# Seeding the candidate-gate PSUM bank with its bias from ScalarE in the column scan

A Trainium2 kernel in raw Bass, reviewed for correctness before it was run.

## The reference

~~~python
import numpy as np
import jax
import jax.numpy as jnp
def _softmax(x, axis=-1):
    return jax.nn.softmax(x, axis=axis)
def _gelu(x):
    return jax.nn.gelu(x, approximate=True)
def _silu(x):
    return jax.nn.silu(x)
def _sigmoid(x):
    return jax.nn.sigmoid(x)
def _layernorm(x, axis=-1, eps=1e-05):
    m = jnp.mean(x, axis=axis, keepdims=True)
    v = jnp.var(x, axis=axis, keepdims=True)
    return (x - m) / jnp.sqrt(v + eps)
def _scatter_add(tgt, idx, src, axis=0):
    return tgt.at[idx].add(src)
def _segment_sum(src, seg, n):
    return jax.ops.segment_sum(src, seg, n)
kernel_name = 'mk_conv_preact_d4_conv_nchw32_r4_dac04b'
def setup_inputs(seed: int=0):
    np.random.seed(seed)
    _w = jnp.asarray
    def _rec_inputs():
        import jax
        import jax.numpy as jnp
        _gk = jax.random.key(seed)
        x = -0.000125 + 0.9999 * jax.random.normal(jax.random.fold_in(_gk, 1), (16, 32, 64, 64), jnp.float32)
        return x
    x = _rec_inputs()
    def _L0_conv_setup():
        import jax, jax.numpy as jnp
        import numpy as np
        from jax import lax
        STRIDE = (1, 1)
        PADDING = (1, 1)
        DILATION = (1, 1)
        GROUPS = 1
        key = jax.random.key(seed)
        k1, k2, k3 = jax.random.split(key, 3)
        x = jax.random.normal(k1, (16, 32, 64, 64), dtype=jnp.float32)
        weight = jax.random.normal(k2, (32, 32, 3, 3), dtype=jnp.float32)
        bias = jax.random.normal(k3, (32,), dtype=jnp.float32)
        return {'x': x, 'weight': weight, 'bias': bias}
    _L0_conv_all = _L0_conv_setup()
    _L0_conv_in = {k: v for k, v in _L0_conv_all.items() if k in ('weight', 'bias')}
    del _L0_conv_all
    def _L1_conv_setup():
        import jax, jax.numpy as jnp
        import numpy as np
        import math
        STATE_SIZE = 32
        def _cell(prev_col, cur_col, weight_ih, bias_ih, weight_hh, bias_hh):
            C = cur_col.shape[-1]
            pad = jnp.pad(prev_col, ((0, 0), (1, 1), (0, 0)))
            x = jnp.concatenate([pad[:, :-2], pad[:, 1:-1], pad[:, 2:]], axis=-1)
            i_vals = jnp.einsum('bhk,ok->bho', x, weight_ih) + bias_ih
            h_vals = jnp.einsum('bhc,oc->bho', cur_col, weight_hh) + bias_hh
            r_i, z_i, n_i = jnp.split(i_vals, 3, axis=-1)
            r_h, z_h, n_h = jnp.split(h_vals, 3, axis=-1)
            r = jax.nn.sigmoid(r_i + r_h)
            z = jax.nn.sigmoid(z_i + z_h)
            n = jnp.tanh(n_i + r * n_h)
            return n * z + cur_col * (1.0 - z)
        key = jax.random.key(seed)
        k1, k2, k3, k4, k5 = jax.random.split(key, 5)
        B, C, H, W = (8, STATE_SIZE, 128, 128)
        std = 1.0 / math.sqrt(C)
        states = jax.random.normal(k1, (B, C, H, W), dtype=jnp.float32)
        weight_ih = jax.random.uniform(k2, (3 * C, 3 * C), minval=-std, maxval=std, dtype=jnp.float32)
        bias_ih = jax.random.uniform(k3, (3 * C,), minval=-std, maxval=std, dtype=jnp.float32)
        weight_hh = jax.random.uniform(k4, (3 * C, C), minval=-std, maxval=std, dtype=jnp.float32)
        bias_hh = jax.random.uniform(k5, (3 * C,), minval=-std, maxval=std, dtype=jnp.float32)
        return {'states': states, 'weight_ih': weight_ih, 'bias_ih': bias_ih, 'weight_hh': weight_hh, 'bias_hh': bias_hh}
    _L1_conv_all = _L1_conv_setup()
    _L1_conv_in = {k: v for k, v in _L1_conv_all.items() if k in ('weight_ih', 'bias_ih', 'weight_hh', 'bias_hh')}
    del _L1_conv_all
    def _L2_conv_setup():
        import jax, jax.numpy as jnp
        import numpy as np
        IN_CH, OUT_CH = (32, 32)
        MODES1, MODES2 = (16, 16)
        SCALE = 1.0 / (IN_CH * OUT_CH)
        key = jax.random.key(seed)
        k1, k2, k3 = jax.random.split(key, 3)
        x = jax.random.normal(k1, (16, IN_CH, 64, 64), dtype=jnp.float32)
        w_real = SCALE * jax.random.uniform(k2, (IN_CH, OUT_CH, MODES1, MODES2), dtype=jnp.float32)
        w_imag = SCALE * jax.random.uniform(k3, (IN_CH, OUT_CH, MODES1, MODES2), dtype=jnp.float32)
        return {'x': x, 'w_real': w_real, 'w_imag': w_imag}
    _L2_conv_all = _L2_conv_setup()
    _L2_conv_in = {k: v for k, v in _L2_conv_all.items() if k in ('w_real', 'w_imag')}
    del _L2_conv_all
    def _L3_conv_setup():
        import jax, jax.numpy as jnp
        import numpy as np
        DIMS = (64, 64)
        key = jax.random.key(seed)
        k1, k2, k3, k4 = jax.random.split(key, 4)
        B, CIN, COUT = (8, 32, 32)
        H, W = DIMS
        WF = W // 2 + 1
        x = jax.random.normal(k1, (B, CIN, H, W), dtype=jnp.float32)
        kernel_re = jax.random.normal(k2, (COUT, CIN, H, WF), dtype=jnp.float32) * 0.05
        kernel_im = jax.random.normal(k3, (COUT, CIN, H, WF), dtype=jnp.float32) * 0.05
        bias = jax.random.normal(k4, (COUT, 1, 1), dtype=jnp.float32) * 0.01
        return {'x': x, 'kernel_re': kernel_re, 'kernel_im': kernel_im, 'bias': bias}
    _L3_conv_all = _L3_conv_setup()
    _L3_conv_in = {k: v for k, v in _L3_conv_all.items() if k in ('kernel_re', 'kernel_im', 'bias')}
    del _L3_conv_all
    return {'x': x, 'L0_conv_weight': _L0_conv_in['weight'], 'L0_conv_bias': _L0_conv_in['bias'], 'L1_conv_weight_ih': _L1_conv_in['weight_ih'], 'L1_conv_bias_ih': _L1_conv_in['bias_ih'], 'L1_conv_weight_hh': _L1_conv_in['weight_hh'], 'L1_conv_bias_hh': _L1_conv_in['bias_hh'], 'L2_conv_w_real': _L2_conv_in['w_real'], 'L2_conv_w_imag': _L2_conv_in['w_imag'], 'L3_conv_kernel_re': _L3_conv_in['kernel_re'], 'L3_conv_kernel_im': _L3_conv_in['kernel_im'], 'L3_conv_bias': _L3_conv_in['bias']}
def reference(x, L0_conv_weight, L0_conv_bias, L1_conv_weight_ih, L1_conv_bias_ih, L1_conv_weight_hh, L1_conv_bias_hh, L2_conv_w_real, L2_conv_w_imag, L3_conv_kernel_re, L3_conv_kernel_im, L3_conv_bias):
    import jax
    import jax.numpy as jnp
    def _L0_conv_ref(x, weight, bias):
        import jax, jax.numpy as jnp
        import numpy as np
        from jax import lax
        STRIDE = (1, 1)
        PADDING = (1, 1)
        DILATION = (1, 1)
        GROUPS = 1
        y = lax.conv_general_dilated(x, weight, window_strides=STRIDE, padding=[(PADDING[0], PADDING[0]), (PADDING[1], PADDING[1])], rhs_dilation=DILATION, dimension_numbers=('NCHW', 'OIHW', 'NCHW'), feature_group_count=GROUPS)
        return y + bias[None, :, None, None]
    def _L1_conv_ref(states, weight_ih, bias_ih, weight_hh, bias_hh):
        import jax, jax.numpy as jnp
        import numpy as np
        import math
        STATE_SIZE = 32
        def _cell(prev_col, cur_col, weight_ih, bias_ih, weight_hh, bias_hh):
            C = cur_col.shape[-1]
            pad = jnp.pad(prev_col, ((0, 0), (1, 1), (0, 0)))
            x = jnp.concatenate([pad[:, :-2], pad[:, 1:-1], pad[:, 2:]], axis=-1)
            i_vals = jnp.einsum('bhk,ok->bho', x, weight_ih) + bias_ih
            h_vals = jnp.einsum('bhc,oc->bho', cur_col, weight_hh) + bias_hh
            r_i, z_i, n_i = jnp.split(i_vals, 3, axis=-1)
            r_h, z_h, n_h = jnp.split(h_vals, 3, axis=-1)
            r = jax.nn.sigmoid(r_i + r_h)
            z = jax.nn.sigmoid(z_i + z_h)
            n = jnp.tanh(n_i + r * n_h)
            return n * z + cur_col * (1.0 - z)
        s = jnp.transpose(states, (3, 0, 2, 1))
        def step(carry, cur_col):
            new_col = _cell(carry, cur_col, weight_ih, bias_ih, weight_hh, bias_hh)
            return (new_col, new_col)
        col0 = s[0]
        _, cols = jax.lax.scan(step, col0, s[1:])
        out = jnp.concatenate([col0[None], cols], axis=0)
        return jnp.transpose(out, (1, 3, 2, 0))
    def _L2_conv_ref(x, w_real, w_imag):
        import jax, jax.numpy as jnp
        import numpy as np
        IN_CH, OUT_CH = (32, 32)
        MODES1, MODES2 = (16, 16)
        SCALE = 1.0 / (IN_CH * OUT_CH)
        B, Ci, H, W = x.shape
        Co, m1, m2 = (w_real.shape[1], w_real.shape[2], w_real.shape[3])
        weights = (w_real + 1j * w_imag).astype(jnp.complex64)
        x_hat = jnp.fft.rfft2(x)
        x_hat_m = x_hat[:, :, :m1, :m2]
        out_m = jnp.einsum('bikl,iokl->bokl', x_hat_m, weights)
        out_hat = jnp.zeros((B, Co, H, W // 2 + 1), dtype=jnp.complex64)
        out_hat = out_hat.at[:, :, :m1, :m2].set(out_m)
        return jnp.fft.irfft2(out_hat, s=(H, W))
    def _L3_conv_ref(x, kernel_re, kernel_im, bias):
        import jax, jax.numpy as jnp
        import numpy as np
        DIMS = (64, 64)
        kernel = kernel_re + 1j * kernel_im
        x_ = jnp.fft.rfftn(x, s=DIMS).astype(kernel.dtype)
        y_ = jnp.einsum('oihw,bihw->bohw', kernel, x_)
        y = jnp.fft.irfftn(y_, s=DIMS)
        return y + bias
    def _gn(v, G=16, eps=1e-05):
        B_, C_, H_, W_ = v.shape
        g = v.reshape(B_, G, C_ // G, H_, W_)
        m = jnp.mean(g, axis=(2, 3, 4), keepdims=True)
        s = jnp.var(g, axis=(2, 3, 4), keepdims=True)
        return ((g - m) / jnp.sqrt(s + eps)).reshape(v.shape)
    def _ln_c(v, eps=1e-06):
        m = jnp.mean(v, axis=1, keepdims=True)
        s = jnp.var(v, axis=1, keepdims=True)
        return (v - m) / jnp.sqrt(s + eps)
    def _ln_t(v, eps=1e-05):
        m = jnp.mean(v, axis=-1, keepdims=True)
        s = jnp.var(v, axis=-1, keepdims=True)
        return (v - m) / jnp.sqrt(s + eps)
    def _to_tokens(v):
        B_, C_, H_, W_ = v.shape
        return v.reshape(B_, C_, H_ * W_).transpose(0, 2, 1)
    def _from_tokens(t, like):
        B_, C_, H_, W_ = like.shape
        return t.transpose(0, 2, 1).reshape(B_, C_, H_, W_)
    x = x + _L0_conv_ref(_gn(x), L0_conv_weight, L0_conv_bias)
    x = x + _L1_conv_ref(_gn(x), L1_conv_weight_ih, L1_conv_bias_ih, L1_conv_weight_hh, L1_conv_bias_hh)
    x = x + _L2_conv_ref(_gn(x), L2_conv_w_real, L2_conv_w_imag)
    x = x + _L3_conv_ref(_gn(x), L3_conv_kernel_re, L3_conv_kernel_im, L3_conv_bias)
    return x
_drawn_inputs = setup_inputs
def setup_inputs(seed=0):
    import zlib
    import numpy as np
    out = dict(_drawn_inputs(seed))
    spreads = {}
    factors = {'L1_conv_weight_ih': 3.629,
     'L1_conv_bias_ih': 8.0,
     'L1_conv_weight_hh': 4.705,
     'L1_conv_bias_hh': 8.0,
     'L2_conv_w_real': 64.0,
     'L2_conv_w_imag': 64.0,
     'L3_conv_kernel_re': 3.511,
     'L3_conv_kernel_im': 3.521,
     'L3_conv_bias': 64.0}
    for name, (base, spread) in spreads.items():
        noise = np.random.default_rng([zlib.crc32(name.encode()), seed]).standard_normal(out[name].shape)
        drawn = base * np.exp(spread * noise) if base else spread * noise
        out[name] = jnp.asarray(drawn.astype(out[name].dtype))
    for name, factor in factors.items():
        out[name] = (out[name] * factor).astype(out[name].dtype)
    return out
~~~

## The kernel before

This version passed the check below.

Parts that the change does not touch are left out, as marked.

~~~python
import numpy as np
import concourse.bass as bass
from concourse import mybir
from contextlib import ExitStack
F32 = mybir.dt.float32
ALU = mybir.AluOpType
ACT = mybir.ActivationFunctionType
B, C, H, W = 16, 32, 64, 64
HM = 4
H4 = H // HM
P = HM * C
ROWS = H4 * W
KW = W // 2
NYQ = W // 2 + 1
PADK = NYQ + 1
MODES = 16
GB = 4
NG = B // GB
TILE = 2 * HM * B
XT = 2 * B
CHUNK_T = 16
CHUNK = CHUNK_T * XT
NCHUNK = 2 * H * 4 // CHUNK_T
PLANES = 3 * HM * B
EPS = 1e-5
WARM_X, WARM_CONV_NORM, WARM_SCAN_END, WARM_OPERAND, WARM_SQUARES, WARM_NORM = 6, 8, 8, 16, 8, 16
# ... lines 27 to 52 left out
KEPT_COLS = dict(ident=P, ih=P, iw=2 * W)
FORWARD_COLS = dict(fw=4 * PADK, fh=2 * H)
def program(nc, x, conv_w, conv_b, scan_wi, scan_wh, scan_b, w2, w3, w9, out_b, group_d, const_d, out):
    ctx = ExitStack()
    with ctx:
        def sem(name):
            return ctx.enter_context(nc.semaphore(name))
        def sb(name, cols):
            return ctx.enter_context(nc.sbuf_tensor(name, [P, cols], F32))
# ... lines 62 to 72 left out
        psum = ctx.enter_context(nc.psum_tensor("psum", [P, 8, 512], F32))
# ... lines 74 to 97 left out
        sc1, sh1 = sm(GB), sm(GB)
        bias_c, bias_o, eps_c = sm(1), sm(1), sm(1)
        bias_s = sm(6)
        PADW = W + 2
        upper = [spec[:, i * H4 * PADW:(i + 1) * H4 * PADW] for i in range(2)]
        lower = [spec[:, (2 + i) * H4 * PADW:(3 + i) * H4 * PADW] for i in range(2)]
        HB = B * H4 // 2
        off = 4 * H4 * PADW
        def scan_buf():
            nonlocal off
            off += HB
            return spec[:, off - HB:off]
        state = [scan_buf() for _ in range(2)]
        upper_e = spec[:, off:off + 4 * HB]
        lower_e = spec[:, off + 4 * HB:off + 8 * HB]
        off += 8 * HB
        def edges_of(h, parity):
            at_ = (2 * parity + h) * HB
            return upper_e[:, at_:at_ + HB], lower_e[:, at_:at_ + HB]
        gr, gz, pre1, pre2, keep, mix = [[scan_buf() for _ in range(2)] for _ in range(6)]
        gn = [psum[:, 4 * h + 2, HB:2 * HB] for h in range(2)]
        bias_z = spec[:, off:off + 4 * C]
        off += 4 * C
        NBR = B // 2 * (H4 + 1)
        straddle_both = spec[:, off:off + 2 * NBR]
        straddle = [straddle_both[:, h * NBR:(h + 1) * NBR] for h in range(2)]
        off += 2 * NBR
        def straddled(h, q, first):
            return straddle[h][q].rearrange("p (b h) -> p b h", h=H4 + 1)[:, :, first:first + H4]
        columns = work[:, 0:B * ROWS]
        stage = work[:, 0:4096]
        by_w = work[:, 4096:8192]
        by_h = work[:, 8192:8192 + C * 4 * PADK]
        w2_m = work[:, 12544:16640]
        diag = [work[:, i * CHUNK_T * PLANES:(i + 1) * CHUNK_T * PLANES] for i in range(3)]
        XS = CHUNK_T * 3 * B
        spare = work[:, 3 * CHUNK_T * PLANES:4 * CHUNK_T * PLANES]
        scaled = [spare[:, i * XS:(i + 1) * XS] for i in range(4)]
        w3_m = [[w2_m[:, 1024 * i + 512 * h:1024 * i + 512 * h + 512] for h in range(2)] for i in range(3)]
        spec9 = conv_m[:, 0:16 * XT]
        l2_scaled = [work[:, 2 * CHUNK_T * PLANES + i * XS:2 * CHUNK_T * PLANES + (i + 1) * XS] for i in range(2)]
        l2_result = [work[:, 7680:8192], spare[:, 5 * CHUNK:6 * CHUNK]]
        l2_gain = [spare[:, CHUNK * i:CHUNK * i + CHUNK] for i in range(4)]
# ... lines 141 to 154 left out
        conv_zeroed, scan_zeroed, pads_zeroed, eps_set = map(sem, ("conv_zeroed", "scan_zeroed", "pads_zeroed", "eps_set"))
        table_in = sem("table_in")
        half0, half1 = sem("half0"), sem("half1")
        carried = sem("carried")
        stat0, stat1 = sem("stat0"), sem("stat1")
        sum0, sum1 = sem("sum0"), sem("sum1")
        dev0, dev1 = sem("dev0"), sem("dev1")
        norm_act, norm_pool = sem("norm_act"), sem("norm_pool")
        conv_done, conv_added = sem("conv_done"), sem("conv_added")
        columns_ready, last_columns = sem("columns_ready"), sem("last_columns")
        bias_spread, bias_turned, bias_written = map(sem, ("bias_spread", "bias_turned", "bias_written"))
        cur_first = [sem(f"cur_first{h}") for h in range(2)]
        cur_in = [sem(f"cur_in{parity}") for parity in range(2)]
        state_ready = [sem(f"state_ready{h}") for h in range(2)]
        sedge_ready = [sem(f"sedge_ready{h}") for h in range(2)]
        h_sum = [sem(f"h_sum{h}") for h in range(2)]
        lower_ready = [sem(f"lower_ready{h}") for h in range(2)]
        straddle_zeroed = sem("straddle_zeroed")
        r_sum, z_sum, n_sum = [[sem(f"{g}_sum{h}") for h in range(2)] for g in "rzn"]
        r_gate, z_gate, n_gate = [[sem(f"{g}_gate{h}") for h in range(2)] for g in "rzn"]
        reset_done = [sem(f"reset_done{h}") for h in range(2)]
        pre_ready = [sem(f"pre_ready{h}") for h in range(2)]
        keep_ready = [sem(f"keep_ready{h}") for h in range(2)]
        mix_ready = [sem(f"mix_ready{h}") for h in range(2)]
        added = [sem(f"added{h}") for h in range(2)]
        staged = [sem(f"staged{q}") for q in range(2)]
        t_done, t_act, t_dve = sem("t_done"), sem("t_act"), sem("t_dve")
        w_done, w_act, w_dve = sem("w_done"), sem("w_act"), sem("w_dve")
        h_done, h_act, h_dve = sem("h_done"), sem("h_act"), sem("h_dve")
        half2 = sem("half2")
        aggregated, stat2, sum2, dev2 = sem("aggregated"), sem("stat2"), sem("sum2"), sem("dev2")
        stat3, sum3, dev3 = sem("stat3"), sem("sum3"), sem("dev3")
        diag_zeroed = sem("diag_zeroed")
        l2_consts, l2_scaled_ready = sem("l2_consts"), sem("l2_scaled_ready")
        l2_spread_act, l2_spread_pool = sem("l2_spread_act"), sem("l2_spread_pool")
        l2_done, l2_moved, l2_turned = sem("l2_done"), sem("l2_moved"), sem("l2_turned")
        l2_both_ready, l2_gain_ready, l2_added = sem("l2_both_ready"), sem("l2_gain_ready"), sem("l2_added")
        mean_col, mirrored, gain_summed = sem("mean_col"), sem("mirrored"), sem("gain_summed")
        scaled_ready, spread_act, spread_pool = sem("scaled_ready"), sem("spread_act"), sem("spread_pool")
        half_mixed, mix_done, y_moved = sem("half_mixed"), sem("mix_done"), sem("y_moved")
        nyq_moved, sym, sym_pool = sem("nyq_moved"), sem("sym"), sem("sym_pool")
        ystaged = sem("ystaged")
        a_done, a_act, a_dve = sem("a_done"), sem("a_act"), sem("a_dve")
# ... lines 198 to 206 left out
        KGN = steps_all(GB)
        EXTRA0 = steps_all(1) + steps_all(GB - 1) - KGN
        STAT3 = 8
        ENERGY = 8.0 / (H * W) ** 2
# ... lines 211 to 252 left out
        STEPS = NCHUNK + 1
# ... lines 254 to 259 left out
        def spread(copy, src, slot, m, *func):
            src = src[C * m:C * m + C, :].rearrange("p (n b) -> p n b", b=B)
            dst = diag[slot][C * m:C * m + C, :].rearrange("p (n q b) -> p n q b", q=HM, b=B)[:, :, m, :]
            return copy(dst, src, *func)
        def symmetrise_step(add, ri, half_b, t_buf, k):
            part = slice(half_b * (B // 2), (half_b + 1) * (B // 2))
            y0 = spec[0:C, 0:H * 4 * XT].rearrange("p (k r q b) -> p k r q b", r=2, q=4, b=B)[:, :, ri, 0, part]
# ... lines 267 to 280 left out
        BY_ACT, BY_DVE = (0, 1, 3, 4, 6, 7), (2, 5)
        T_ORDER = (4, 6, 0, 2, 5, 7, 1, 3)
# ... lines 283 to 288 left out
        def _(sp):
# ... lines 290 to 296 left out
            for hi in range(HM):
                lo, up = max(0, hi - 1), min(HM, hi + 2)
                sp.dma_start(sv[C * hi:C * hi + C, 0:3, C * lo:C * up],
                             scan_wi[:, :, C * (lo - hi + 1):C * (up - hi + 1)]).then_inc(scan_w_in, 16)
                sp.dma_start(sv[C * hi:C * hi + C, 3:5, C * hi:C * hi + C], scan_wh[:, 0:2]).then_inc(scan_w_in, 16)
                sp.dma_start(sv[C * hi:C * hi + C, 6, C * hi:C * hi + C], scan_wh[:, 2]).then_inc(scan_w_in, 16)
            sp.dma_start(sv[P - C:P, 0:3, 0:C], scan_wi[:, :, 2 * C:3 * C]).then_inc(scan_w_in, 16)
            sp.dma_start(sv[0:C, 0:3, P - C:P], scan_wi[:, :, 0:C]).then_inc(scan_w_in, 16)
            sp.dma_start(kept[:, :], const_d[:, 0:sum(KEPT_COLS.values())]).then_inc(const_in, 16)
            sp.dma_start(forward_m, const_d[:, sum(KEPT_COLS.values()):]).then_inc(const_in, 16)
            SIDES = ((upper_e, slice(0, P // 2)), (lower_e, slice(P // 2, P)))
            def first_current(h):
                for e, q in SIDES:
                    sp.dma_start(e[q, 2 * HB + h * HB:2 * HB + (h + 1) * HB],
                                 columns[q, 2 * HB + h * HB:2 * HB + (h + 1) * HB]).then_inc(cur_first[h], 16)
            def current(w, parity):
                for e, q in SIDES:
                    sp.dma_start(e[q, parity * 2 * HB:(parity + 1) * 2 * HB],
                                 columns[q, ds(w * (2 * HB), 2 * HB)]).then_inc(cur_in[parity], 16)
            sp.wait_ge(pads_zeroed, 12)
            sp.wait_ge(columns_ready, B // 2)
# ... lines 318 to 359 left out
        def _(pool):
# ... lines 361 to 364 left out
            for hm in range(HM):
                q = slice(C * hm, C * hm + C)
                pool.dma_start(bias_o[q, :], out_b).then_inc(small_in, 16)
                pool.dma_start(bias_s[q, :], scan_b).then_inc(small_in, 16)
            nc.gpsimd.memset(scan_m[:, :], 0.0).then_inc(scan_zeroed, 1)
            def normalise_parts(j, u, first=False):
                pool.wait_ge(stat0, sc0_ready(None if first else j, u))
                if not (first and u < 2):
# ... lines 373 to 377 left out
                for i, (q, to, of) in enumerate(parts):
# ... lines 379 to 381 left out
                    nc.gpsimd.tensor_scalar(to, of, sc0[j % 2][q, u:u + 1], sh0[j % 2][q, u:u + 1],
                                            ALU.mult, ALU.add).then_inc(norm_pool, 1)
            pool.wait_ge(scan_zeroed, 1)
            pool.wait_ge(pads_zeroed, 12)
# ... lines 386 to 391 left out
            def add_state(h, w):
                col = image[:, h * (B // 2 * ROWS):(h + 1) * (B // 2 * ROWS)] \
                    .rearrange("p (n w) -> p n w", w=W)[:, :, ds(w, 1)]
                nc.gpsimd.tensor_tensor(col, col, state[h].unsqueeze(2), ALU.add).then_inc(added[h], 1)
            def scan_step(h, w):
                pool.wait_ge(mix_ready[h], w)
# ... lines 398 to 464 left out
        def _(pe):
# ... lines 466 to 471 left out
            def in_two(out, stationary, moving):
                for o in (slice(0, P // 2), slice(P // 2, P)):
                    last = mm(out[o], stationary[:, o], moving, start=True, stop=True)
                return last
            def sum0_of(lo, n, need):
                pe.wait_ge(stat0, need)
                mm(psum[:, 7, 2 * lo:2 * (lo + n)], group_m[:, :], mv0[:, 2 * lo:2 * (lo + n)],
                   start=True, stop=True).then_inc(sum0, 1)
            def sum1_of(lo, n, need):
                pe.wait_ge(stat1, need)
                mm(psum[:, 6, 2 * lo:2 * (lo + n)], group_m[:, :], mv1[:, 2 * lo:2 * (lo + n)],
                   start=True, stop=True).then_inc(sum1, 1)
            def conv_group(j, first, last):
                for u in range(GB):
# ... lines 486 to 490 left out
                    for half in range(2):
                        n = 2 * u + half
                        if not (first and n < 4):
                            pe.wait_ge(conv_added, j * 8 + (n - 3))
                        for kx in range(3):
                            for i, rows_ in enumerate(both):
                                o = slice(i * (P // 2), (i + 1) * (P // 2))
                                last_mm = mm(psum[o, n % 4, :], cv[:, kx, o], rows_[:, 8 * half:8 * half + 8, kx:kx + W],
                                             start=kx == 0, stop=kx == 2)
                        last_mm.then_inc(conv_done, 1)
# ... lines 501 to 503 left out
            sum0_of(0, 1, steps_mean(1))
            pe.wait_ge(pads_zeroed, 12)
            keep_warm(WARM_X, upper_e[0:96, 0:HB])
            pe.wait_ge(conv_w_in, 16 * 6)
            sum0_of(1, GB - 1, steps_all(1) + steps_mean(GB - 1))
            conv_group(0, True, False)
            for j in range(1, NG - 1):
                conv_group(j, False, False)
            pe.wait_ge(const_in, 32)
            pe.wait_ge(bias_spread, 4)
            for g in range(4):
                for row in (C, 2 * C):
                    last = mm(psum[row:row + C, 5, P * g:P * g + P], bias_z[:, C * g:C * g + C], cm["ident"],
                              start=True, stop=True)
            last.then_inc(bias_turned, 1)
            conv_group(NG - 1, False, True)
            sum1_of(0, GB - 1, (NG - 1) * KGN + steps_mean(GB - 1))
            keep_warm(WARM_CONV_NORM, group_m)
            sum1_of(GB - 1, 1, (NG - 1) * KGN + steps_all(GB - 1) + steps_mean(1))
            keep_warm(WARM_CONV_NORM, group_m)
            QUARTERS = [slice(C * hm, C * hm + C) for hm in range(HM)]
            def from_state(h, g, starts=False):
                moving = (straddled(h, slice(0, P), 0), state[h], state[h], straddled(h, slice(0, P), 1))
                for hm in (1, 2, 0, 3):
                    last = mm(psum[QUARTERS[hm], 4 * h + g, 0:HB], sv[:, g, QUARTERS[hm]], moving[hm],
                              start=starts, stop=True)
                return last
            def from_column(h, g, parity, stops=False):
                up, lo = edges_of(h, parity)
                for q, e in zip(QUARTERS, (up, up, lo, lo)):
                    last = mm(psum[q, 4 * h + g, 0:HB], sv[:, 3 + g, q], e, start=True, stop=stops)
                return last
            def half_step(h, w, parity, nth):
                if nth is None:
                    pe.wait_ge(cur_first[h], 32)
                else:
                    pe.wait_ge(cur_in[parity], nth * 32)
                    pe.wait_ge(r_gate[h], w - 1)
                    pe.wait_ge(z_gate[h], w - 1)
                    pe.wait_ge(reset_done[h], w - 1)
                from_column(h, 0, parity)
                from_column(h, 1, parity)
                from_column(h, 3, parity, True).then_inc(h_sum[h], 1)
                pe.wait_ge(sedge_ready[h], w)
                pe.wait_ge(lower_ready[h], w)
                from_state(h, 0).then_inc(r_sum[h], 1)
                from_state(h, 2, True).then_inc(n_sum[h], 1)
                from_state(h, 1).then_inc(z_sum[h], 1)
            pe.wait_ge(scan_w_in, 16 * 14)
            pe.wait_ge(bias_written, 2)
            pe.wait_ge(conv_added, 2 * B)
            half_step(0, 1, 1, None)
            pe.wait_ge(stat1, (NG - 1) * KGN + steps_all(GB - 1) + steps_all(1))
            half_step(1, 1, 1, None)
            with pe.Fori(0, (W - 4) // 4) as i:
                for k in range(4):
                    for h in range(2):
                        half_step(h, i * 4 + (k + 2), k % 2, i * 2 + (k // 2 + 1))
            for w in (W - 2, W - 1):
                for h in range(2):
                    half_step(h, w, w % 2, w // 2)
            bw = by_w.rearrange("p (c m e) -> p m c e", m=P, e=2)
            bh = by_h.rearrange("p (b k c e) -> p b e k c", b=GB, c=C, e=2)
            sg = stage.rearrange("p (q h b w) -> p q h b w", q=2, b=2, w=W)
            pe.wait_ge(const_in, 32)
            pe.wait_ge(r_gate[1], W - 1)
            keep_warm(WARM_SCAN_END, cm["ident"])
            for h in range(2):
                pe.wait_ge(z_gate[h], W - 1)
                pe.wait_ge(pre_ready[h], W - 1)
            def transposes(j, first=False):
                for n in range(8):
                    if first and n % 2 == 0 and n < 4:
# ... lines 577 to 586 left out
            def over_w(j, first):
                pe.wait_ge(t_act, j * 6 + 6)
                pe.wait_ge(t_dve, j * 2 + 2)
                for k in range(6):
# ... lines 591 to 600 left out
                    last.then_inc(w_done, 1)
            def over_h(j, last_group=False):
                if last_group:
                    for n in (5, 4):
# ... lines 605 to 609 left out
                if last_group:
                    pe.wait_ge(stat2, NG + 2)
                    mm(psum[:, 7, 0:2 * B], group_m, mv, start=True, stop=True).then_inc(sum2, 1)
                for n in range(8):
                    if last_group:
# ... lines 615 to 681 left out
            def sum_gain(c):
                pe.wait_ge(l2_gain_ready, c + 1)
                if c == 0:
                    pe.wait_ge(mean_col, 4)
                mm(psum[:, 7, :], group_m, l2_gain[c], start=c == 0, stop=c == 3).then_inc(gain_summed, 1)
            pe.wait_ge(w2_in, 16)
            small_product(0)
# ... lines 689 to 699 left out
            pe.wait_ge(stat3, 1)
            mm(psum[:, 5, 0:B], group_m, delta, start=True, stop=True).then_inc(sum3, 1)
            for c in range(1, 4):
                sum_gain(c)
# ... lines 704 to 727 left out
            def back_transposes(j, first):
# ... lines 729 to 736 left out
                for i_, n in enumerate(T_ORDER if first else range(8)):
# ... lines 738 to 745 left out
                    last.then_inc(a_done, 1)
            def back(j, first, last_group=False):
                pe.wait_ge(a_act, j * 6 + 6)
                pe.wait_ge(a_dve, j * 2 + 2)
# ... lines 750 to 776 left out
        def _(act):
            a = nc.scalar.activation
            def deviation(d, v_, lo, n, stat_sem, need, dev_sem):
                act.wait_ge(stat_sem, need)
                a(d[:, lo:lo + n], v_[:, lo:lo + n], ACT.Sqrt, bias=eps_c).then_inc(dev_sem, 1)
            def normalise(j, u, first=False):
                act.wait_ge(stat0, sc0_ready(None if first else j, u))
                if not (first and u < 2):
# ... lines 785 to 820 left out
            deviation(rstd_in0, var0, 1, GB - 1, stat0, steps_all(1) + steps_var(GB - 1), dev0)
            conv_group(0, True, False)
            for j in range(1, NG - 1):
                conv_group(j, False, False)
            act.wait_ge(scan_zeroed, 1)
            act.wait_ge(bias_turned, 1)
            sv = scan_m[:, :].rearrange("p (k m) -> p k m", m=P)
            turned = psum[:, 5, 0:4 * P].rearrange("p (k m) -> p k m", m=P)
            for row, o in ((C, slice(P // 2, P)), (2 * C, slice(0, P // 2))):
                a(sv[row:row + C, 3:7, o], turned[row:row + C, :, o], ACT.Copy).then_inc(bias_written, 1)
            conv_group(NG - 1, False, True)
            before = (NG - 1) * KGN
            deviation(rstd_in1, var1, 0, GB - 1, stat1, before + steps_var(GB - 1), dev1)
            act.wait_ge(stat1, before + steps_all(GB - 1))
            to_columns(NG - 1, (0, 1))
            before += steps_all(GB - 1)
            deviation(rstd_in1, var1, GB - 1, 1, stat1, before + steps_var(1), dev1)
            to_columns(NG - 1, (2,))
            act.wait_ge(stat1, before + steps_all(1))
            to_cols(a, NG - 1, GB - 1, slice(0, W // 2), ACT.Identity, scale=sc1[:, GB - 1:GB],
                    bias=sh1[:, GB - 1:GB]).then_inc(columns_ready, 1)
            ROWS_23 = slice(P // 2, P)
            def state_edges(h, w):
                act.wait_ge(state_ready[h], w + 1)
                a(straddled(h, ROWS_23, 1), state[h][ROWS_23].rearrange("p (b h) -> p b h", h=H4),
                  ACT.Copy).then_inc(sedge_ready[h], 1)
            def reset_gate(h, w):
                act.wait_ge(r_sum[h], w)
                a(gr[h], psum[:, 4 * h, 0:HB], ACT.Sigmoid).then_inc(r_gate[h], 1)
            def update_gate(h, w):
                act.wait_ge(z_sum[h], w)
                a(gz[h], psum[:, 4 * h + 1, 0:HB], ACT.Sigmoid).then_inc(z_gate[h], 1)
            def candidate(h, w):
                act.wait_ge(pre_ready[h], w)
                a(gn[h], pre2[h], ACT.Tanh).then_inc(n_gate[h], 1)
            def scan_step(w):
                reset_gate(0, w)
                update_gate(0, w)
                state_edges(1, w - 1)
                candidate(0, w)
                reset_gate(1, w)
                update_gate(1, w)
                state_edges(0, w)
                candidate(1, w)
            act.wait_ge(straddle_zeroed, 1)
            state_edges(0, 0)
            for w in range(1, 4):
                scan_step(w)
            with act.Fori(1, W // 4) as i:
                for k in range(4):
                    scan_step(i * 4 + k)
            act.wait_ge(added[0], W)
            for i in range(2):
                to_stage(a, 0, 0, ACT.Copy, rows_=slice(8 * i, 8 * i + 8)).then_inc(staged[0], 1)
            act.wait_ge(added[1], W)
            def move_by_w(j):
                for i, n in enumerate(BY_ACT):
                    act.wait_ge(t_done, j * 8 + (n + 1))
                    by_channel(a, by_w, n, ACT.Copy).then_inc(t_act, 1)
            def forward(j, last_group=False):
                for k in range(6):
                    act.wait_ge(w_done, j * 6 + (k + 1))
                    for ri in range(2):
                        to_by_h(a, k, 0, ri, ACT.Copy).then_inc(w_act, 1)
                if not last_group:
                    move_by_w(j + 1)
# ... lines 887 to 890 left out
                for n in (0, 1, 2, 4) if last_group else (0, 1, 2, 4, 6, 8):
                    act.wait_ge(h_done, j * 9 + (n + 1))
                    to_spectrum(a, j, n, ACT.Copy).then_inc(h_act, 1)
            move_by_w(0)
            act.wait_ge(t_done, 8)
            to_stage(a, 1, 1, ACT.Copy).then_inc(staged[1], 1)
            with act.Fori(0, NG - 1) as j:
                forward(j)
            forward(NG - 1, True)
            def last_spectrum(n):
                act.wait_ge(h_done, (NG - 1) * 9 + (n + 1))
                to_spectrum(a, NG - 1, n, ACT.Copy, bank=4).then_inc(h_act, 1)
            def spread_small(c):
                act.wait_ge(l2_scaled_ready, 2 * c + 2)
                if c >= 2:
                    act.wait_ge(l2_done, c - 1)
                for m in (0, 1):
                    spread(a, l2_scaled[c % 2], c % 2, m, ACT.Copy).then_inc(l2_spread_act, 1)
            def move_small(c):
                act.wait_ge(l2_done, c + 1)
                if c >= 2:
                    act.wait_ge(l2_turned, c - 1)
                a(l2_result[c % 2], psum[:, c, :], ACT.Copy).then_inc(l2_moved, 1)
            act.wait_ge(diag_zeroed, 2)
            spread_small(0)
# ... lines 916 to 926 left out
            def move_nyquist(t, ri):
                src = psum[C * t:C * t + C, 4, :].rearrange("p (k r q b) -> p r q k b", k=4, r=2, q=4)
                dst = nyq[0:C, :].rearrange("p (r q k t b) -> p r q k t b", r=2, q=4, k=4, b=B)
                a(dst[:, ri, :, :, t], src[:, ri], ACT.Copy).then_inc(nyq_moved, 1)
            act.wait_ge(diag_zeroed, 3)
            for s_ in range(STEPS):
# ... lines 933 to 935 left out
                for m in (0, 1):
                    spread(a, scaled[s_ % 4], s_ % 3, m, ACT.Copy).then_inc(spread_act, 1)
                if 9 <= s_ < 17:
                    move_nyquist((s_ - 9) // 2, (s_ - 9) % 2)
            def move_transposes(j, order):
                for i, n in enumerate(order):
                    if i in BY_ACT:
                        act.wait_ge(a_done, j * 8 + (i + 1))
                        by_channel(a, by_kh, n, ACT.Copy).then_inc(a_act, 1)
            def move_kh(j):
                for k in range(4):
                    act.wait_ge(b_done, j * 8 + (2 * k + 2))
                    for ri in range(2):
                        to_kw(a, k, 0, ri, ACT.Copy).then_inc(b_act, 1)
            yv = ystage.rearrange("p (n b) -> p n b", b=GB)
            sv_ = spec[:, :].rearrange("p (n b) -> p n b", b=B)
            move_transposes(0, T_ORDER)
            a(yv[:, 0:512], sv_[:, 0:512, GB:2 * GB], ACT.Copy).then_inc(ystaged, 1)
            with act.Fori(0, NG - 1) as j:
                move_kh(j)
# ... lines 956 to 958 left out
        def _(dve):
# ... lines 960 to 1006 left out
            def add_conv(j, u, halves=(0, 1)):
                for half in halves:
                    dve.wait_ge(conv_done, j * 8 + (2 * u + half + 1))
                    part = image[:, ds(j * (GB * ROWS) + (2 * u + half) * 512, 512)]
                    v.scalar_tensor_tensor(out=part, in0=psum[:, (2 * u + half) % 4, :], scalar=bias_c[:, 0:1],
                                           in1=part, op0=ALU.add, op1=ALU.add).then_inc(conv_added, 1)
            def conv_group(j, first, last):
                before1 = chain(norm1, 0, GB, (j - 1) * KGN) if not first else None
                next0 = chain(norm0[(j + 1) % 2], 0, GB, (j + 1) * KGN + EXTRA0) if not last else None
                for u in range(GB):
# ... lines 1017 to 1022 left out
                    if not (first and u == 0):
                        add_conv(j, u - 1)
                        if not (first and u == 1):
                            dve.wait_ge(carried, j * GB + (u - 1))
                        dve.wait_ge(conv_added, j * 8 + 2 * u)
                        v.memset(carrier, 0.0).then_inc(carried, 1)
                        half_stats(bn1, half1, *((j - 1, GB - 1) if u == 0 else (j, u - 1)))
# ... lines 1030 to 1053 left out
                v.memset(lower_e[C * i:C * i + C], float(i)).then_inc(pads_zeroed, 1)
            dve.wait_ge(x_first[0], 16)
            half_stats(bn0, half0, 0, 0)
            one, rest = chain(norm0[0], 0, 1, 0), chain(norm0[0], 1, GB - 1, steps_all(1))
            one[0](2)
            dve.wait_ge(x_first[1], 16)
            half_stats(bn0, half0, 0, 1)
            one[1](1)
            dve.wait_ge(pads_zeroed, 12)
            one[2](1)
            for u in range(2, GB):
                dve.wait_ge(x_first[u], 16)
                half_stats(bn0, half0, 0, u)
            rest[0](8)
            rest[1](2)
            rest[2](2)
            conv_group(0, True, False)
            for j in range(1, NG - 1):
                conv_group(j, False, False)
            dve.wait_ge(small_in, 16 * 8)
            v.memset(straddle_both, 0.0).then_inc(straddle_zeroed, 1)
            v.memset(bias_z, 0.0).then_inc(bias_spread, 1)
            dve.wait_ge(bias_spread, 1)
            v.tensor_copy(bias_z[:, 0:3 * C:C + 1], bias_s[:, 0:3]).then_inc(bias_spread, 1)
            v.tensor_copy(bias_z[:, 3:3 + C + 2:C + 1], bias_s[:, 3:5]).then_inc(bias_spread, 1)
            v.tensor_copy(bias_z[:, 3 * C + 5:3 * C + 6], bias_s[:, 5:6]).then_inc(bias_spread, 1)
            conv_group(NG - 1, False, True)
            three, one = chain(norm1, 0, GB - 1, (NG - 1) * KGN), chain(norm1, GB - 1, 1, (NG - 1) * KGN + steps_all(GB - 1))
            three[0](8 * NG - 2)
            for half in range(2):
                add_conv(NG - 1, GB - 1, (half,))
                dve.wait_ge(conv_added, 2 * B - 1 + half)
                half_stats(bn1, half1, NG - 1, GB - 1, (half,))
            three[1](NG)
            dve.wait_ge(columns_ready, B - GB)
            three[2](NG)
            one[0](8 * NG)
            one[1](NG + 1)
            one[2](NG + 1)
            to_cols(v.tensor_scalar, NG - 1, GB - 1, slice(W // 2, W), sc1[:, GB - 1:GB], sh1[:, GB - 1:GB],
                    ALU.mult, ALU.add).then_inc(last_columns, 1)
            for h in range(2):
                if h == 1:
                    dve.wait_ge(columns_ready, B)
                v.tensor_copy(state[h], columns[:, h * HB:h * HB + HB]).then_inc(state_ready[h], 1)
            def new_state(h, w):
                dve.wait_ge(r_gate[h], w)
                dve.wait_ge(h_sum[h], w)
                v.tensor_tensor(pre1[h], gr[h], psum[:, 4 * h + 3, 0:HB], ALU.mult).then_inc(reset_done[h], 1)
                dve.wait_ge(reset_done[h], w)
                dve.wait_ge(n_sum[h], w)
                v.scalar_tensor_tensor(out=pre2[h], in0=psum[:, 4 * h + 2, 0:HB], scalar=bias_s[:, 2:3], in1=pre1[h],
                                       op0=ALU.add, op1=ALU.add).then_inc(pre_ready[h], 1)
                dve.wait_ge(z_gate[h], w)
                dve.wait_ge(lower_ready[h], w)
                v.scalar_tensor_tensor(out=keep[h], in0=gz[h], scalar=1.0, in1=columns[:, ds(w * (2 * HB) + h * HB, HB)],
                                       op0=ALU.subtract, op1=ALU.mult).then_inc(keep_ready[h], 1)
                dve.wait_ge(n_gate[h], w)
                v.tensor_tensor(mix[h], gn[h], gz[h], ALU.mult).then_inc(mix_ready[h], 1)
                dve.wait_ge(mix_ready[h], w)
                dve.wait_ge(keep_ready[h], w)
                dve.wait_ge(added[h], w)
                dve.wait_ge(sedge_ready[h], w)
                v.tensor_tensor(state[h], mix[h], keep[h], ALU.subtract).then_inc(state_ready[h], 1)
            with dve.Fori(0, (W - 1) // 3) as i:
                for k in range(3):
                    for h in range(2):
                        new_state(h, i * 3 + (k + 1))
            dve.wait_ge(added[0], W)
            to_stage(v.tensor_copy, 0, 1).then_inc(staged[1], 1)
            dve.wait_ge(added[1], W)
            n2 = [NG]
            def step2(ins):
                n2[0] += 1
# ... lines 1128 to 1132 left out
            def mean_of_all():
                settle2()
                step2(v.tensor_tensor(sq, m16[:, :, 0], m16[:, :, 0], ALU.mult))
                settle2()
                step2(v.tensor_tensor(m16[:, :, 1], m16[:, :, 1], sq, ALU.add))
                assert n2[0] == NG + 2
            def variance_of_all():
# ... lines 1140 to 1146 left out
            def move_by_w(j):
                for n in BY_DVE:
                    dve.wait_ge(t_done, j * 8 + (n + 1))
                    by_channel(v.tensor_copy, by_w, n).then_inc(t_dve, 1)
            def forward(j, last_group=False):
                for k in range(6):
                    dve.wait_ge(w_done, j * 6 + (k + 1))
# ... lines 1154 to 1217 left out
            def gain(c):
# ... lines 1219 to 1221 left out
                v.scalar_tensor_tensor(out=l2_both, in0=chunk(c), scalar=2.0, in1=turned(c),
                                       op0=ALU.mult, op1=ALU.add).then_inc(l2_both_ready, 1)
                dve.wait_ge(l2_both_ready, c + 1)
                v.tensor_tensor(l2_gain[c], l2_both, turned(c), ALU.mult).then_inc(l2_gain_ready, 1)
            def add_small(c):
                v.tensor_tensor(chunk(c), chunk(c), turned(c), ALU.add).then_inc(l2_added, 1)
            def mean_column():
                o = psum[0:C, 0, 0:B]
                v.scalar_tensor_tensor(out=sq[0:C, :], in0=o, scalar=1.0, in1=shift[0:C, :],
                                       op0=ALU.mult, op1=ALU.add).then_inc(mean_col, 1)
                dve.wait_ge(mean_col, 2)
                v.scalar_tensor_tensor(out=mean[0:C, :], in0=dc, scalar=2.0, in1=sq[0:C, :],
                                       op0=ALU.mult, op1=ALU.add).then_inc(mean_col, 1)
                dve.wait_ge(mean_col, 3)
                dve.wait_ge(l2_gain_ready, 1)
                v.scalar_tensor_tensor(out=l2_gain[0][0:C, 0:B], in0=mean[0:C, :], scalar=0.5, in1=sq[0:C, :],
                                       op0=ALU.mult, op1=ALU.mult).then_inc(mean_col, 1)
                dve.wait_ge(l2_added, 1)
                v.tensor_tensor(dc, dc, sq[0:C, :], ALU.add).then_inc(mean_col, 1)
                dve.wait_ge(mean_col, 5)
                v.tensor_copy(delta[0:C, :], dc).then_inc(stat3, 1)
            def mirror(half_):
# ... lines 1244 to 1246 left out
                for sign, ri in ((0.5, 0), (-0.5, 1)):
                    dst = col0[:, H - lo:H - hi:-1, ri, :]
                    v.scalar_tensor_tensor(out=dst, in0=o[:, lo:hi, ri, :], scalar=sign, in1=dst,
                                           op0=ALU.mult, op1=ALU.add).then_inc(mirrored, 1)
            gain(0)
            add_small(0)
# ... lines 1253 to 1327 left out
            def add_result(j):
                for n in range(8):
                    dve.wait_ge(c_done, j * 8 + (n + 1))
                    for i in range(2):
                        part = images(j).rearrange("p (b h w) -> p h b w", b=GB, w=W)[:, 2 * n + i]
                        res = psum[:, n, 256 * i:256 * i + 256].rearrange("p (b w) -> p b w", b=GB)
                        v.scalar_tensor_tensor(out=part, in0=res, scalar=bias_o[:, 0:1], in1=part,
                                               op0=ALU.add, op1=ALU.add).then_inc(image_done, 1)
            yv = ystage.rearrange("p (n b) -> p n b", b=GB)
            sv_ = spec[:, :].rearrange("p (n b) -> p n b", b=B)
# ... lines 1338 to 1346 left out
def kernel(x, L0_conv_weight, L0_conv_bias, L1_conv_weight_ih, L1_conv_bias_ih, L1_conv_weight_hh,
# ... lines 1348 to 1369 left out
    args = [nc.dram_tensor(f"{n}_dram", a.shape, F32, kind="ExternalInput").ap() for n, a in arrays.items()]
    args.append(nc.dram_tensor("out_dram", [P, B * ROWS], F32, kind="ExternalOutput").ap())
# ... lines 1372 to 1376 left out
~~~

## The change

The scan's candidate gate needs its input bias added before the tanh. ScalarE now copies a prepared bias tile into the candidate's PSUM bank ahead of each step, and TensorE accumulates the state product onto it with `start=False`. VectorE's step on the critical path then becomes a plain `tensor_tensor` add instead of a three-operand instruction. The fills sit between gate activations, so that they run while ScalarE would otherwise wait.

~~~diff
--- before.py
+++ after.py
@@ -115,8 +115,9 @@
             at_ = (2 * parity + h) * HB
             return upper_e[:, at_:at_ + HB], lower_e[:, at_:at_ + HB]
         gr, gz, pre1, pre2, keep, mix = [[scan_buf() for _ in range(2)] for _ in range(6)]
         gn = [psum[:, 4 * h + 2, HB:2 * HB] for h in range(2)]
+        bias_n = scan_buf()
         bias_z = spec[:, off:off + 4 * C]
         off += 4 * C
         NBR = B // 2 * (H4 + 1)
         straddle_both = spec[:, off:off + 2 * NBR]
@@ -172,8 +173,10 @@
         straddle_zeroed = sem("straddle_zeroed")
         r_sum, z_sum, n_sum = [[sem(f"{g}_sum{h}") for h in range(2)] for g in "rzn"]
         r_gate, z_gate, n_gate = [[sem(f"{g}_gate{h}") for h in range(2)] for g in "rzn"]
         reset_done = [sem(f"reset_done{h}") for h in range(2)]
+        bias_n_set = sem("bias_n_set")
+        bias_filled = [sem(f"bias_filled{h}") for h in range(2)]
         pre_ready = [sem(f"pre_ready{h}") for h in range(2)]
         keep_ready = [sem(f"keep_ready{h}") for h in range(2)]
         mix_ready = [sem(f"mix_ready{h}") for h in range(2)]
         added = [sem(f"added{h}") for h in range(2)]
@@ -521,18 +524,19 @@
             keep_warm(WARM_CONV_NORM, group_m)
             sum1_of(GB - 1, 1, (NG - 1) * KGN + steps_all(GB - 1) + steps_mean(1))
             keep_warm(WARM_CONV_NORM, group_m)
             QUARTERS = [slice(C * hm, C * hm + C) for hm in range(HM)]
-            def from_state(h, g, starts=False):
+            def from_state(h, g):
                 moving = (straddled(h, slice(0, P), 0), state[h], state[h], straddled(h, slice(0, P), 1))
                 for hm in (1, 2, 0, 3):
                     last = mm(psum[QUARTERS[hm], 4 * h + g, 0:HB], sv[:, g, QUARTERS[hm]], moving[hm],
-                              start=starts, stop=True)
+                              start=False, stop=True, skip_group_check=True)
                 return last
             def from_column(h, g, parity, stops=False):
                 up, lo = edges_of(h, parity)
                 for q, e in zip(QUARTERS, (up, up, lo, lo)):
-                    last = mm(psum[q, 4 * h + g, 0:HB], sv[:, 3 + g, q], e, start=True, stop=stops)
+                    last = mm(psum[q, 4 * h + g, 0:HB], sv[:, 3 + g, q], e, start=True, stop=stops,
+                              skip_group_check=True)
                 return last
             def half_step(h, w, parity, nth):
                 if nth is None:
                     pe.wait_ge(cur_first[h], 32)
@@ -546,9 +550,10 @@
                 from_column(h, 3, parity, True).then_inc(h_sum[h], 1)
                 pe.wait_ge(sedge_ready[h], w)
                 pe.wait_ge(lower_ready[h], w)
                 from_state(h, 0).then_inc(r_sum[h], 1)
-                from_state(h, 2, True).then_inc(n_sum[h], 1)
+                pe.wait_ge(bias_filled[h], w)
+                from_state(h, 2).then_inc(n_sum[h], 1)
                 from_state(h, 1).then_inc(z_sum[h], 1)
             pe.wait_ge(scan_w_in, 16 * 14)
             pe.wait_ge(bias_written, 2)
             pe.wait_ge(conv_added, 2 * B)
@@ -852,17 +857,24 @@
                 a(gz[h], psum[:, 4 * h + 1, 0:HB], ACT.Sigmoid).then_inc(z_gate[h], 1)
             def candidate(h, w):
                 act.wait_ge(pre_ready[h], w)
                 a(gn[h], pre2[h], ACT.Tanh).then_inc(n_gate[h], 1)
+            def fill_bias(h):
+                a(psum[:, 4 * h + 2, 0:HB], bias_n, ACT.Copy).then_inc(bias_filled[h], 1)
             def scan_step(w):
                 reset_gate(0, w)
+                fill_bias(1)
                 update_gate(0, w)
                 state_edges(1, w - 1)
                 candidate(0, w)
                 reset_gate(1, w)
+                fill_bias(0)
                 update_gate(1, w)
                 state_edges(0, w)
                 candidate(1, w)
+            act.wait_ge(bias_n_set, 1)
+            act.wait_ge(conv_added, 2 * B)
+            fill_bias(0)
             act.wait_ge(straddle_zeroed, 1)
             state_edges(0, 0)
             for w in range(1, 4):
                 scan_step(w)
@@ -1071,8 +1083,9 @@
             for j in range(1, NG - 1):
                 conv_group(j, False, False)
             dve.wait_ge(small_in, 16 * 8)
             v.memset(straddle_both, 0.0).then_inc(straddle_zeroed, 1)
+            v.tensor_copy(bias_n, bias_s[:, 2:3].broadcast_to([P, HB])).then_inc(bias_n_set, 1)
             v.memset(bias_z, 0.0).then_inc(bias_spread, 1)
             dve.wait_ge(bias_spread, 1)
             v.tensor_copy(bias_z[:, 0:3 * C:C + 1], bias_s[:, 0:3]).then_inc(bias_spread, 1)
             v.tensor_copy(bias_z[:, 3:3 + C + 2:C + 1], bias_s[:, 3:5]).then_inc(bias_spread, 1)
@@ -1101,10 +1114,9 @@
                 dve.wait_ge(h_sum[h], w)
                 v.tensor_tensor(pre1[h], gr[h], psum[:, 4 * h + 3, 0:HB], ALU.mult).then_inc(reset_done[h], 1)
                 dve.wait_ge(reset_done[h], w)
                 dve.wait_ge(n_sum[h], w)
-                v.scalar_tensor_tensor(out=pre2[h], in0=psum[:, 4 * h + 2, 0:HB], scalar=bias_s[:, 2:3], in1=pre1[h],
-                                       op0=ALU.add, op1=ALU.add).then_inc(pre_ready[h], 1)
+                v.tensor_tensor(pre2[h], pre1[h], psum[:, 4 * h + 2, 0:HB], ALU.add).then_inc(pre_ready[h], 1)
                 dve.wait_ge(z_gate[h], w)
                 dve.wait_ge(lower_ready[h], w)
                 v.scalar_tensor_tensor(out=keep[h], in0=gz[h], scalar=1.0, in1=columns[:, ds(w * (2 * HB) + h * HB, HB)],
                                        op0=ALU.subtract, op1=ALU.mult).then_inc(keep_ready[h], 1)
~~~

## The check

The check is the build for the chip, then a run in the instruction-level simulator with its race detector on. The run must end, and the outputs must be finite and agree with the reference within bounds. The ways it can end:

A. it passes
B. a data race: two accesses to the same memory (SBUF, PSUM or DRAM) that nothing orders, a PSUM bank conflict among them
C. a semaphore race: a wait that different increments can meet, or an increment or clear that is not ordered with a wait and can change what the wait sees
D. deadlock or hang: instructions wait on each other for ever, whether the build finds the cycle, the simulator stops, or the run times out
E. NaN or inf turns up in an output or on the way
F. wrong values: finite, but they differ from the reference by more than the check allows
G. a read of memory that was never written or still holds another tile's data, or an access out of bounds
H. the build refuses the kernel: no space, an operand or instruction that the hardware rules do not allow, or a check of the builder such as low-precision accumulation
I. the chip stops the program with an error

## The review, before the run

**Space and setup.** With HB = 128, `off` runs 4224, 4480, 5504 and 7040. `bias_n` ends at 7168, `bias_z` at 7296 and the straddles at 7568. `spec` is indexed to at least 8192, so they fit. `bias_n` is written after `small_in`, and ScalarE waits `bias_n_set`. Safe.

**Counts and deadlock.** For h=0 there is one fill before the loop and one per step, so `bias_filled[0]` reaches w before step w. For h=1 the fill follows `reset_gate(0, w)`, which needs only `r_sum[0]`, and TensorE issues that before `half_step(1, w)`. `fill_bias(0)` needs `r_sum[1]`, which is signalled before the new wait in that half step. No cycle.

**Fill against matmul and candidate read.** `pe.wait_ge(bias_filled[h], w)` orders the fill before the matmul. The next fill of h follows `candidate(h, w)`, which waited `pre_ready[h]`, so VectorE's read of columns 0:HB is over. The first fill of bank 2 waits `conv_added` 32. The first fill of bank 6 follows ScalarE's wait for all of `stat1`. The surplus last `fill_bias(0)` precedes `z_gate[1]` W-1, which TensorE awaits. Safe.

**Fill against the tanh result: least trusted.** `gn` is `psum[:, 4 * h + 2, HB:2 * HB]`, the other columns of the bank that the fill writes. VectorE reads it in `v.tensor_tensor(mix[h], gn[h], gz[h], ALU.mult)` after `n_gate[h]`.

- ScalarE runs `candidate(0, w)`, `reset_gate(1, w)`, `fill_bias(0)`. The only wait after the tanh is `r_sum[1]` >= w.
- That wait rests on `sedge_ready[1]` and `lower_ready[1]` at w, hence on the state of step w-1. Nothing visible ties it to `mix[0]` of step w, and no wait on `mix_ready[0]` stands before the fill.
- `fill_bias(1)` has the same hole. It follows `candidate(1, w-1)` and waits only `r_sum[0]` >= w, while `mix[1]` of step w-1 may still be reading bank 6.

The columns are disjoint, but the bank and all four quadrants are shared. The Trainium skill's page "PSUM — Partial Sum Buffer" says that ScalarE and VectorE in one bank and quadrant collide even at disjoint columns. Using its sibling VectorE and ScalarE cycle tables, `reset_gate` at 128 columns takes about 250 ns and `mix` about 258 ns, so a close overlap is plausible. The old code had only TensorE's write here, ordered after `mix` through `state_ready` and `sedge_ready`.

**Written-bits.** Accumulating onto a ScalarE write works only where a matmul has left the bit set.

- Bank 2: the last convolution into it wrote all 512 columns on both partition halves, so all bits are set.
- Bank 6: its last visible writer is `sum1_of(GB - 1, 1, ...)` with `start=True`, over columns 6:8 and 128 partitions. This clears the bank's bits and sets only those two columns.
- `keep_warm` is hidden. It cannot use bank 6 without destroying the sums, and its wait on `r_gate[1]` at the scan's end suggests bank 4.

So at w=1, h=1, `from_state(1, 2)` overwrites the seed in 126 of 128 columns, and the candidate loses a bias of up to about 1.41. From w=2 the bits are set. Eight images therefore get a wrong column 1, which also feeds later columns. The convolution residual is large, with a spread near 17, which dilutes the error, but an fp32 comparison probably still sees it. The race check would come before that comparison.

**Operands.** The new add takes one PSUM and one SBUF input, and fp32 writes to PSUM are legal. `skip_group_check` is on both matmul helpers, so open groups should not stop the run.

Chances: A 7, B 49, C 1, D 2, E 1, F 35, G 1, H 3, I 1.

Forecast: B

## The result

The version failed with a data race.

~~~text
PsumBankConflict: PSUM bank conflict (core 0): Activation WRITE(psum) and the earlier DVE READ(psum) both use PSUM bank 2, partitions 0-31, and nothing orders them: the earlier instruction is DVE instruction #250 and engine Activation is only synchronized with DVE instructions through #248. Two engines may not access one 2048-byte PSUM bank within the same 32-partition quadrant at the same time, reads included and whether or not their bytes overlap (here partitions 0-127 on DVE and 0-127 on Activation): the bank is one single-ported RAM per partition and the hardware does not arbitrate. On trn2 the NEFF runs to completion and NRT reports TRAINIUM_NC_ERROR_TYPE_PSUM_COLLISION (NRT_EXEC_COMPLETED_WITH_ERR, code 1004), a colliding read can return corrupted data and a colliding Activation or DVE write is mostly dropped; measured for every pairing of a PE write, an Activation read or write and a DVE read or write in one block, clean across quadrants and across banks. Order the two with a semaphore wait, or put them on different banks. (neuron-cc's scheduler fences such pairs, in a pass concourse does not run; Tile serializes the accesses to each PSUM bank.)
Prior Instruction I-4515 : DVE TensorTensor wait:S[n_gate0]>=R[DVE_tmp_4497] out=[dt.float32@spec_set+6784:[[16384, 128], [1, 128]]] in=[dt.float32@psum_set+1152:[[4096, 128], [1, 128]], dt.float32@spec_set+5760:[[16384, 128], [1, 128]]] op=AluOpType.mult  update:S[mix_ready0]++1
Current Instruction I-3513 : ACT Activation out=[dt.float32@psum_set+1024:[[4096, 128], [1, 128]]] in=[dt.float32@spec_set+7040:[[16384, 128], [1, 128]], 0, 1, 0] func=ActivationFunctionType.Copy  update:S[bias_filled0]++1
~~~

## The repair

A later version passed the same check. Against the failing version:

~~~diff
--- before.py
+++ after.py
@@ -852,28 +852,30 @@
             def reset_gate(h, w):
                 act.wait_ge(r_sum[h], w)
                 a(gr[h], psum[:, 4 * h, 0:HB], ACT.Sigmoid).then_inc(r_gate[h], 1)
             def update_gate(h, w):
                 act.wait_ge(z_sum[h], w)
                 a(gz[h], psum[:, 4 * h + 1, 0:HB], ACT.Sigmoid).then_inc(z_gate[h], 1)
             def candidate(h, w):
                 act.wait_ge(pre_ready[h], w)
                 a(gn[h], pre2[h], ACT.Tanh).then_inc(n_gate[h], 1)
-            def fill_bias(h):
+            def fill_bias(h, mixed=None):
+                if mixed is not None:
+                    act.wait_ge(mix_ready[h], mixed)
                 a(psum[:, 4 * h + 2, 0:HB], bias_n, ACT.Copy).then_inc(bias_filled[h], 1)
             def scan_step(w):
                 reset_gate(0, w)
-                fill_bias(1)
+                fill_bias(1, None if isinstance(w, int) and w == 1 else w - 1)
                 update_gate(0, w)
                 state_edges(1, w - 1)
                 candidate(0, w)
                 reset_gate(1, w)
-                fill_bias(0)
+                fill_bias(0, w)
                 update_gate(1, w)
                 state_edges(0, w)
                 candidate(1, w)
             act.wait_ge(bias_n_set, 1)
             act.wait_ge(conv_added, 2 * B)
             fill_bias(0)
             act.wait_ge(straddle_zeroed, 1)
             state_edges(0, 0)
             for w in range(1, 4):
~~~

## Which parts matter

Each of these was run through the same check:

- only the part of the repair at lines 861 to 861 (from `def fill_bias(h):`) of the failing version: failed with a data race, as before
- the repair without its part at lines 865 to 865 (from `fill_bias(1)`) of the failing version: failed with a data race, as before
- the repair without its part at lines 870 to 870 (from `fill_bias(0)`) of the failing version: failed with a data race, as before

## Why

**The lines at fault.** The change adds a second ScalarE write to this PSUM bank inside the scan, beside the tanh: `a(psum[:, 4 * h + 2, 0:HB], bias_n, ACT.Copy)`. The same bank already holds the tanh result, `gn = [psum[:, 4 * h + 2, HB:2 * HB] for h in range(2)]`, which VectorE reads in `v.tensor_tensor(mix[h], gn[h], gz[h], ALU.mult)`. The new fills wait for nothing that follows that read.

**Matching the message.** HB is 16 × 16 / 2 = 128. Bank 2 starts at column 2 × 512 = 1024, so `psum_set+1024` is the fill and `psum_set+1152` is `gn[0]`. Counting `off` forward puts `gz[0]` at 5760, `mix[0]` at 6784 and `bias_n` at 7040, as printed. The two instructions are therefore `fill_bias(0)` and the `mix[0]` product. Their columns are disjoint, but they share the bank and all four quadrants.

**Why nothing orders them.** ScalarE runs `candidate(0, w)`, `reset_gate(1, w)`, `fill_bias(0)`.

- `candidate` waited on `pre_ready[0]`, which the `pre2` add raises. In `new_state` the order is `pre2`, `keep`, `mix`. If `mix` is #250 and the count leaves out separate waits, `pre2` is #248, which is how far the tool says ScalarE is synchronised.
- `reset_gate(1, w)` waits on `r_sum[1]`. Through `half_step` that leads back to `sedge_ready[1]` and `lower_ready[1]`. The first goes back to the state of step w-1, which is older than #248, and the message shows that the second reaches no further either.
- VectorE can start `mix[0]` only after `n_gate[0]`, which `candidate` itself raises. So `mix` and the following fill both come after the same point in ScalarE's stream, and no wait orders one against the other.

`fill_bias(1)` has the same gap. It comes after `candidate(1, w-1)`, then `reset_gate(0, w)`, and no wait covers `mix[1]` of step w-1 in bank 6.

**The repair.** `fill_bias` gains `act.wait_ge(mix_ready[h], mixed)`. VectorE raises `mix_ready[h]` on the mix instruction itself, once per step. `fill_bias(0, w)` therefore starts after `mix[0]` of step w, and `fill_bias(1, ... w - 1)` after `mix[1]` of step w-1. The `pre2` read was already covered by the wait in `candidate`, so no VectorE access to the bank inside the scan is left open. This is a real ordering and cures the race. It adds no cycle, because the gates and the candidate that each mix waits for stand earlier in ScalarE's stream, and the repaired version ran to its end.

**Which parts count.** The edit at the function head alone failed with a data race, since no caller passes a step. Leaving out the `fill_bias(1)` edit failed with a data race, and so did leaving out the `fill_bias(0)` edit. Both calls need their wait. The exemption at w = 1 only reflects that no `mix[1]` exists yet; it was not run separately. `bias_n`, the `start=False` accumulation, `skip_group_check` and VectorE's new add stand unchanged in the version that passed.

**Not settled.** The texts of the partial runs are not shown, so bank 6 as their meeting place when the `fill_bias(1)` edit is missing rests on the code. The trip at which the first conflict fell is not shown. Nor is it shown whether every written-bit of bank 6 is set at the first accumulation. By the printed code its last `start=True` matmul, `sum1_of(GB - 1, 1, ...)`, leaves only columns 6 and 7 set, unless the hidden `keep_warm` writes that bank. The repaired version keeps that scheme and agrees with the reference within bounds, which does not show that the first seed there survives.

## On a chip

Yes, whenever the two accesses meet in time, which no run above shows. The Trainium skill's page "PSUM — Partial Sum Buffer" reports that a ScalarE write and a VectorE read in one bank and quadrant raise a collision even on disjoint columns: the run ends with status 1004 and the read mostly returns wrong data, although a write that collides only with a read lands intact. A corrupted `mix` would enter the state and, through it, later columns. Apart from the collision, the same page calls 0 the only seed from ScalarE or VectorE that is safe whatever the written-bits; the repair leaves that risk open in bank 6 at w = 1.

## The review in hindsight

The forecast was right, for the reason that the tool gave. The deciding step was to look at the other columns of the bank that the fill writes, and then to list every wait between the tanh and the fill: "The only wait after the tanh is `r_sum[1]` >= w." It also found the twin gap in `fill_bias(1)`, which the partial runs confirm as a separate necessary edit.

The paragraph on written-bits is sounder than one of its reasons. It states that the state product "overwrites the seed in 126 of 128 columns". One ground is "It cannot use bank 6 without destroying the sums", which does not follow as put. `sum1_of` uses only columns 0 to 7 of bank 6, and a matmul with `start=True` into other columns clears bits but leaves that data. The other ground, the wait at the scan's end, is better. There `keep_warm` runs after `r_gate[1]` and before the waits on `pre_ready`, so a write to bank 6 would not be ordered with VectorE's reads of it, unless hidden lines order them. If `keep_warm` uses one bank at every call, the overwrite at w = 1 is likely by the printed code, though no run shows it. What did not come true is that the comparison "probably still sees it": the repaired version has the same seeding and passed. A smaller slip is "The old code had only TensorE's write here", for `candidate` already wrote the tanh into that bank.

## What to carry to other kernels

When a new write goes into a PSUM bank, list every access by another engine to that whole bank and its quadrants, not only to the columns written. For each one that must come before the write, find a wait on the writing engine that is raised by that access or by something ordered after its end; a wait satisfied by an earlier instruction of the same engine does not cover it. For each one that must come after the write, find a wait on the other engine that is raised by the write or by something ordered after its end. When the same helper is called for two halves at different places in a loop, check each call on its own: here each needed its own wait with its own step number.
